# A change to a kernel

A Trainium2 kernel in raw Bass. Each change is traced through the code before it is run; then its result is given, and at the end why.

## The inputs

From the reference program:

~~~python
kernel_name = 'mk_vit_tower_d2_tok_img768_r4_24424e'
~~~

The reference program's inputs, by name, type and shape:

~~~text
x: float32 [64, 3, 64, 64]
L0_tok_ln_gamma: float32 [3840]
L0_tok_ln_beta: float32 [3840]
L0_tok_w: float32 [3840, 192]
L0_tok_b: float32 [192]
L0_attn_w_qkv: float32 [192, 576]
L0_attn_b_qkv: float32 [576]
L0_attn_scale: float32 [12]
L0_attn_w_proj: float32 [192, 192]
L0_attn_b_proj: float32 [192]
L0_ffn_gumbel_weights: float32 [3]
L0_ffn_n1l_g: float32 [192]
L0_ffn_n1l_b: float32 [192]
L0_ffn_n1s_g: float32 [192]
L0_ffn_n1s_b: float32 [192]
L0_ffn_w_qkv: float32 [192, 576]
L0_ffn_w_proj: float32 [192, 192]
L0_ffn_b_proj: float32 [192]
L0_ffn_n2l_g: float32 [192]
L0_ffn_n2l_b: float32 [192]
L0_ffn_n2s_g: float32 [192]
L0_ffn_n2s_b: float32 [192]
L0_ffn_w_fc1: float32 [192, 768]
L0_ffn_b_fc1: float32 [768]
L0_ffn_w_fc2: float32 [768, 192]
L0_ffn_b_fc2: float32 [192]
L1_attn_W_attn: float32 [576, 192]
L1_attn_W_out: float32 [192, 192]
L1_attn_lambda_q1: float32 [8]
L1_attn_lambda_k1: float32 [8]
L1_attn_lambda_q2: float32 [8]
L1_attn_lambda_k2: float32 [8]
L1_ffn_Wg: float32 [192, 4]
L1_ffn_bg: float32 [4]
L1_ffn_We: float32 [4, 192, 8]
L1_ffn_be: float32 [4, 8]
L1_ffn_W1: float32 [4, 8, 192, 768]
L1_ffn_b1: float32 [4, 8, 768]
L1_ffn_W2: float32 [4, 8, 768, 192]
L1_ffn_b2: float32 [4, 8, 192]
~~~

## The kernel

This version passes the check below. Parts that the changes do not touch are left out, as marked.

~~~python
from contextlib import ExitStack
import numpy as np
import concourse.bass as bass
from concourse import mybir
from concourse.alu_op_type import AluOpType as ALU
ACT = mybir.ActivationFunctionType
F32 = mybir.dt.float32
U32 = mybir.dt.uint32
I32 = mybir.dt.int32
F16 = mybir.dt.float16
AX_X = mybir.AxisListType.X
P = 128
B, NCH, IMG, PATCH = 64, 3, 64, 16
SIDE = IMG // PATCH
NTOK = SIDE * SIDE
TOK = B * NTOK
T = TOK // P
TB = P // NTOK
D = 192
HC = D // 2
H, HH, HD = 12, 6, 16
QUAD = 32
QB = QUAD // NTOK
QH = QUAD // HD
HALF = TOK // 2
IB = B // 2
HID = 768
MC = HID // P
NSH = 5
NF = NCH * ((PATCH + 2) ** 2 - 4)
FC, FP = 8, P
SQ = 32
ONPE = 4
BETAS, SQUARES, SQUARES_AT = 4, (5, 7), 256
NPATCH = PATCH * PATCH * NSH * NCH
KEEP = (D, D // 2, D // 3)
G, E, KG, KE = 4, 8, 2, 4
NE = G * E
EPS_LN, EPS_GATE = 1e-5, 1e-6
LAMBDA_INIT = 0.8 - 0.6 * float(np.exp(-0.3 * 12))
KSEL = KG * KE
SLOTS = TOK
W2N = MC * D + MC
AHEAD = 4
STAGE = 2
REST = D - P
W1N = HID + MC // 2 * P
ROWN = D + NE
MAXT = KSEL * T + NE
GROUPS = ((0, 4), (4, 8))
WEIGH = 4
FIRST = 16
CELL = E * E + E
PACK, PACKED = 3, (NE + 1) // 3
NEG = -1.0e30
def tower_order():
    return [
        ("tok", "T", 0), ("pixels", "T", (0, 6)), ("ln", "A", 0), ("put", "A", 0), ("xT", "A", 0), ("pixels", "T", (6, 8)), ("qk", "A", (0, 0)),
        ("tok", "T", 1), ("ln", "A", 1), ("qk", "A", (0, 1)), ("front", "A", (0, 0)), ("put", "A", 1), ("front", "A", (0, 1)), ("xT", "A", 1),
        ("back", "A", (0, 0)), ("qk", "A", (1, 0)), ("back", "A", (0, 1)), ("bias", "A", 0), ("V", "A", 0), ("av", "A", (0, 0)), ("V", "A", 1), ("gumbel", "B", 0), ("av", "A", (0, 1)),
        ("av", "A", (0, 2)), ("av", "A", (0, 3)), ("av", "A", (0, 4)), ("qk", "A", (1, 1)), ("av", "A", (0, 5)), ("ln", "z", 0),
        ("front", "A", (1, 0)), ("put", "z", 0), ("back", "A", (1, 0)), ("front", "A", (1, 1)), ("ln", "B", 0), ("back", "A", (1, 1)),
        ("put", "B", 0), ("av", "A", (1, 0)), ("xT", "B", 0), ("V", "B", 0), ("av", "A", (1, 1)), ("av", "A", (1, 2)), ("qk", "B", (0, 0)),
        ("qk", "B", (0, 1)), ("front", "B", (0, 0)), ("back", "B", (0, 0)), ("av", "A", (1, 3)), ("front", "B", (0, 1)), ("back", "B", (0, 1)),
        ("av", "A", (1, 4)), ("av", "B", (0, 0)), ("av", "A", (1, 5)), ("ln", "z", 1), ("av", "B", (0, 1)), ("put", "z", 1), ("ln", "B", 1),
        ("av", "B", (0, 2)), ("put", "B", 1), ("xT", "B", 1), ("av", "B", (0, 3)), ("av", "B", (0, 4)), ("qk", "B", (1, 0)), ("qk", "B", (1, 1)),
        ("front", "B", (1, 0)), ("av", "B", (0, 5)), ("ln", "M", 0), ("V", "B", 1), ("put", "M", 0), ("xT", "M", 0), ("back", "B", (1, 0)),
        ("lambda", "D", 0), ("front", "B", (1, 1)), ("back", "B", (1, 1)), ("fc1", "M", (0, 0, 3)), ("av", "B", (1, 0)), ("fc1", "M", (0, 1, 3)),
        ("av", "B", (1, 1)), ("fc2", "M", 0), ("fc2", "M", 1), ("ffn", "M", 0), ("ffn", "M", 1), ("fc2", "M", 2), ("ffn", "M", 2), ("fc2", "M", 3),
        ("av", "B", (1, 2)), ("ffn", "M", 3), ("av", "B", (1, 3)), ("ln", "D", 0), ("av", "B", (1, 4)), ("put", "D", 0), ("av", "B", (1, 5)),
        ("ln", "M", 1), ("put", "M", 1), ("xT", "D", 0), ("heads_in", "D", 0), ("xT", "M", 1), ("heads_in", "D", 1), ("fc1", "M", (1, 0, 2)),
        ("scores", "D", 0), ("probs", "D", 0), ("fc1", "M", (1, 0, 1)), ("heads_in", "D", 2), ("fc1", "M", (1, 0, 0)), ("scores", "D", 1),
        ("fc1", "M", (1, 1, 2)), ("heads_out", "D", 0), ("heads_proj", "D", 0), ("scores", "D", 2), ("heads_in", "D", 3), ("heads_add", "D", 0), ("fc1", "M", (1, 1, 1)),
        ("probs", "D", 1), ("probs", "D", 2), ("fc1", "M", (1, 1, 0)), ("scores", "D", 3),
        ("fc2", "M", 4), ("ffn", "M", 4), ("ln", "D", 1), ("heads_out", "D", 1), ("probs", "D", 3), ("put", "D", 1), ("xT", "D", 1), ("heads_proj", "D", 1),
        ("heads_in", "D", 4), ("heads_add", "D", 1), ("fc2", "M", 5), ("scores", "D", 4), ("ffn", "M", 5), ("ln", "D", 2), ("heads_out", "D", 2),
        ("probs", "D", 4), ("put", "D", 2), ("xT", "D", 2), ("heads_proj", "D", 2), ("heads_in", "D", 5), ("heads_add", "D", 2), ("fc2", "M", 6),
        ("scores", "D", 5), ("ffn", "M", 6), ("ln", "D", 3), ("heads_out", "D", 3), ("probs", "D", 5), ("put", "D", 3), ("xT", "D", 3),
        ("heads_proj", "D", 3), ("heads_in", "D", 6), ("heads_add", "D", 3), ("ln", "R", 0), ("fc2", "M", 7), ("scores", "D", 6), ("ffn", "M", 7),
        ("ln", "D", 4), ("heads_out", "D", 4), ("probs", "D", 6), ("put", "D", 4), ("xT", "D", 4), ("heads_proj", "D", 4),
        ("heads_in", "D", 7), ("heads_add", "D", 4), ("norm", "R", 0), ("scores", "D", 7), ("heads_out", "D", 5), ("heads_proj", "D", 5),
        ("heads_add", "D", 5), ("heads_out", "D", 6), ("heads_proj", "D", 6), ("probs", "D", 7), ("gates", "R", 0), ("heads_out", "D", 7),
        ("heads_proj", "D", 7), ("heads_add", "D", 6), ("heads_add", "D", 7), ("ln", "R", 1),
        ("cT", "R", 0), ("places", "R", 0), ("slots", "R", 0), ("norm", "R", 1), ("hot", "R", (0, 2)), ("gates", "R", 1), ("begin", "R", 0),
        ("rows", "R", (0, 2)), ("places", "R", 1), ("hot", "R", (2, 4)), ("rows", "R", (2, 4)), ("slots", "R", 1), ("counts", "R", 0),
        ("cT", "R", 1), ("rows", "R", (4, 8)), ("begin", "R", 1), ("table", "R", 0),
    ]
def pixel_layout():
    order = [(c, i, j) for c in range(NCH) for i in range(-1, PATCH + 1) for j in range(-1, PATCH + 1)
             if not (i in (-1, PATCH) and j in (-1, PATCH))]
    moves = [(0, 0), (0, -1), (0, 1), (-1, 0), (1, 0)]
    rows = np.full((NSH, FC * FP), -1, np.int64)
    for f, (c, i, j) in enumerate(order):
        for v, (di, dj) in enumerate(moves):
            pi, pj = i - di, j - dj
            if 0 <= pi < PATCH and 0 <= pj < PATCH:
                rows[v, f] = (pi * PATCH + pj) * NSH * NCH + v * NCH + c
    return order, rows
def attended(n, s):
    return tuple(4 * n + s - d if 0 <= s - d < 4 else None for d in range(3))
def group(L, n):
    return (n + 3, n + 4) if L == "D" and n else GROUPS[n]
def repeat(ap, axis, n):
    ap = ap.unsqueeze(axis)
    shape = list(ap.shape)
    shape[axis] = n
    return ap.broadcast_to(shape)
def vit_tower(nc, a, out):
    ctx = ExitStack()
    with ctx:
        def sb(name, shape, dtype=F32):
            return ctx.enter_context(nc.sbuf_tensor(name, shape, dtype))
        normed_rows = nc.dram_tensor("normed_rows", (TOK + P, ROWN), F32, kind="Internal").ap()
        sems = {}
        def sem(name):
            if name not in sems:
                sems[name] = ctx.enter_context(nc.semaphore(name))
            return sems[name]
        ident = sb("ident", [P, P])
        ones = sb("ones", [P, P])
        blockmask = sb("blockmask", [P, TB])
        headmask = sb("headmask", [HC, QH])
        selfmask = sb("selfmask", [HC, NTOK])
        tri = sb("tri", [P, E * E])
        fold = sb("fold", [FP, 2 * NSH * FC + FC])
        gamma5 = fold[:, 0:NSH * FC].rearrange("p (v c) -> p v c", v=NSH)
        beta5 = fold[:, NSH * FC:2 * NSH * FC].rearrange("p (v c) -> p v c", v=NSH)
        cnt = fold[:, 2 * NSH * FC:]
        cnt_wide = sb("cnt_wide", [FP, FC, SQ])
        square_rows = sb("square_rows", [P, TOK // 4])
        minus_half = sb("minus_half", [P, T])
        tokb = sb("tokb", [1, D])
        bias = {name: sb(f"bias_{name}", [P, D]) for name in ("A", "B", "M", "BS", "MS")}
        value_bias = sb("value_bias", [HC, 2, P])
        cols_sb = sb("cols_sb", [HC, 26])
        b1_sb = sb("b1_sb", [P, MC])
        gum = sb("gum", [P, 5])
        lamv = sb("lamv", [P, 4, 8])
        lam = sb("lam", [P, 8])
        headfac = sb("headfac", [P, 2, H])
        wab = sb("wab", [P, 2 * 2 * 3 * D])
        weights = {L: wab[0:HC, n * 6 * D:(n + 1) * 6 * D].rearrange("p (k n) -> p k n", k=2) for n, L in enumerate("AB")}
        weights["D"] = sb("wqkvD", [HC, 2, 3 * D])
        wout = {L: sb(f"wout{L}", [HC, 2, D]) for L in "ABS"}
        wout["D"] = sb("woutD", [P, 2, D])
        w1_space = sb("w1_space", [P, 2 * HID])
        w1 = w1_space[0:HC, :].rearrange("p (k m) -> p k m", k=2)
        w2_space = sb("w2_space", [P, W2N])
        w2 = w2_space[:, 0:MC * D].rearrange("p (m d) -> p m d", m=MC)
        w2small = sb("w2small", [P, MC * sum(KEEP)])
        w2s = [w2small[:, MC * sum(KEEP[:i]):MC * sum(KEEP[:i + 1])].rearrange("p (m n) -> p m n", m=MC) for i in range(3)]
        slot1 = sb("slot1", [P, NE])
        prefix = sb("prefix", [P, P])
        steps = sb("steps", [P, T - 1])
        slots_u = sb("slots_u", [P, T, KSEL], U32)
        picks = sb("picks", [P, T, KSEL])
        picks_rows = sb("picks_rows", [P, T, KSEL], F16)
        iota_wide = sb("iota_wide", [P, P, KSEL], F16)
        iota = sb("iota", [P, P])
        less_tok = sb("less_tok", [P, T])
        row_hot = sb("row_hot", [P, T, P, KSEL], F16)
        table_u = sb("table_u", [P, MAXT + 8], U32)
        starts = sb("starts", [P, NE + 2], I32)
        packed = sb("packed", [1, 2, PACKED], I32)
        landed = sb("landed", [1, P], I32)
        first_f = sb("first_f", [P, NE + 1])
        parity = sb("parity", [1, P], I32)
        number_u = sb("number_u", [P, 2], U32)
        fetch_u = sb("fetch_u", [P, 2], U32)
        wr = sb("wr", [HC, 2, G + NE])
        route = sb("route", [P, G + NE])
        b2all = sb("b2all", [NE, D])
        h = sb("h", [P, T, D])
        zx = sb("zx", [P, 2 * T * D])
        z = zx[:, 0:T * D].rearrange("p (t d) -> p t d", t=T)
        xn = zx[:, T * D:2 * T * D].rearrange("p (t d) -> p t d", t=T)
        tile_hot = zx[:].bitcast(F16).rearrange("p (s a) -> p s a", a=MAXT)
        v_space = sb("v_space", [P, T * D + FC])
        V = v_space[:, 0:T * D].rearrange("p (t d) -> p t d", t=T)
        xT = sb("xT", [HC, 2, TOK])
        oT = sb("oT", [HC, 2, 2, P])
        oT_heads = sb("oT_heads", [P, 2, 2, P])
        stats = sb("stats", [P, T, 6])
        mv = sb("mv", [P, T, 2])
        rstd = sb("rstd", [P, T])
        numbers = sb("numbers", [P, T + 1])
        tokst = sb("tokst", [P, T, 4])
        tmpt = sb("tmpt", [P, 2, D])
        colsum = sb("colsum", [P, D])
        cbias = sb("cbias", [P, D])
        smx = sb("smx", [HC, 2, IB])
        ssum = sb("ssum", [HC, 2, IB])
        srec = sb("srec", [HC, 2, IB])
        arena = sb("arena", [P, 24320])
        at = [0]
        def view(parts, n):
            v = arena[0:parts, at[0]:at[0] + n]
            at[0] += n
            return v
        w5 = view(FP, NSH * FC * D).rearrange("p (c v n) -> p c v n", c=FC, v=NSH)
        xf, xsq = [], []
        for n in range(2):
            xf.append(view(FP, FC * HALF).rearrange("p (c t) -> p c t", c=FC))
            xsq.append(view(FP, FC * HALF).rearrange("p (c t) -> p c t", c=FC))
        weff = v_space[0:FP, :].rearrange("p (c n) -> p c n", c=FC)
        foldsum = z[0:FP, 0, :]
        betasum = z[0:FP, 1, :]
        beta_rows = z[:, 2, :]
        beta_wide = zx[0:FP, T * D:T * D + ONPE * FC * SQ].rearrange("p (v c m) -> p v c m", v=ONPE, c=FC)
        at[0] = 0
        qD = view(P, T * D).rearrange("p (t n) -> p t n", t=T)
        prodS = [view(P, H * H * HD) for _ in range(2)]
        prodV = [view(P, H * H * HD) for _ in range(2)]
        scD = [view(P, 2 * H * H) for _ in range(3)]
        mxD = [view(P, 2 * H) for _ in range(3)]
        peff = [view(P, H * H) for _ in range(2)]
        behind_heads = at[0]
        qbd, prob, spread_v, qk = [], [], [], []
        for n in range(2):
            at[0] = n * behind_heads
            qbd += [view(HC, IB * QUAD).rearrange("p (b h i) -> p b h i", b=IB, h=QH) for _ in range(2)]
            prob.append(view(HC, 2 * HALF).rearrange("p (f x) -> p f x", f=2))
            spread_v.append(view(P, T // 2 * H * QUAD).rearrange("p (t h q x) -> p t h q x", t=T // 2, h=H // 2, q=2))
            qk.append(view(HC, 4 * HALF).rearrange("p (o x) -> p o x", o=4))
            if n == 0:
                hT_large = view(P, MC * HALF).rearrange("p (m t) -> p m t", m=MC)
                assert at[0] <= behind_heads
        ptbd = [view(P, H * P).rearrange("p (h b i) -> p h b i", h=H, b=TB) for _ in range(3)]
        behind_attention = at[0]
        at[0] = behind_heads
        hT = [view(P, MC * HALF).rearrange("p (m t) -> p m t", m=MC) for _ in range(3)] + [hT_large]
# ... lines 232 to 268 left out
        def gview(which, part):
            return gparts[which, part]
        bank = [ctx.enter_context(nc.psum_tensor(f"bank{i}", [P, 512], F32)) for i in range(8)]
# ... lines 272 to 275 left out
        def use(b, *key):
            uses[key] = (b, used[b])
            used[b] += 1
        def claim(*key):
            b, k = uses[key]
            if k:
                nc.tensor.wait_ge(free[b], k)
            return bank[b]
        def filled(eng, *key):
            b, k = uses[key]
            eng.wait_ge(full[b], k + 1)
            return bank[b]
        def was_read(eng, *key):
            b, k = uses[key]
            eng.wait_ge(free[b], k + 1)
        def full_of(*key):
            return full[uses[key][0]]
        def free_of(*key):
            return free[uses[key][0]]
        ORDER = tower_order()
        def plan(step, L, n):
            if step == "tok" and n == 0:
                for t in range(T):
                    use(t, "tok", t)
            elif step == "xT":
                for k in range(2):
                    use((k if n == 0 or L != "D" else 2 if n < 4 else 0), L, "xT", n, k)
            elif step == "qk":
                half, f = n
                for o in (f, 2 + f):
                    use(2 + o // 2, L, "qk", half, o)
            elif step == "V":
                for t in range(4 * n, 4 * n + 4):
                    use(t % 2, L, "V", t)
            elif step == "front":
                half, f = n
                use(2 + f, L, "score", half, f)
            elif step == "av":
                t, q, p = attended(*n)
                if t is not None:
# ... lines 316 to 320 left out
                if p is not None:
                    use(7, L, "proj", p)
            elif step == "bias":
                use(7, "bias")
            elif step == "fc1":
                half, part, i = n
# ... lines 327 to 330 left out
            elif step == "heads_in":
                use(4 + n % 2, L, "qk", n)
                use(6, L, "V", n)
            elif step == "heads_out":
# ... lines 335 to 358 left out
        def load(eng, lot, dst, src):
            lots[lot] = lots.get(lot, 0) + 16
            eng.dma_start(dst, src).then_inc(sem(f"in_{lot}"), 16)
        LOT = {"fold": 16, "const": 16 * 4, "late": 16 * 6, "A": 16 * 2, "B": 16 * 2, "D": 16 * 2, "mlp": 16 * 2, "small": 16 * 10, "tokb": 16,
               "route": 16 * 2}
        def loaded(eng, lot):
            eng.wait_ge(sem(f"in_{lot}"), LOT[lot])
        halves = "(k p) n -> p k n"
        def load_expert(eng, u, e):
            one = bass.ds(e, 1)
            eng.dma_start(mo_w1[u], a["moe_w1"][one].rearrange("o p n -> p (o n)")).then_inc(sem(f"in_expert{u}"), 16)
            eng.dma_start(mo_w2[u], a["moe_w2"][one].rearrange("o p n -> p (o n)")).then_inc(sem(f"in_expert{u}"), 16)
        def expert_start(eng, e, least):
            return eng.value_load(starts[0:1, bass.ds(e, 1)], min_val=least, max_val=MAXT)
        block = ctx.enter_context(nc.Block())
        @block.sync
        def _(sp):
# ... lines 376 to 392 left out
            for L in "ABM":
                load(sp, "small", bias[L][:], a[f"bias{L}"].broadcast_to([P, D]))
            load(sp, "small", b2all[:], a["moe_b2"])
            load(sp, "small", route[:], a["route"].broadcast_to([P, G + NE]))
# ... lines 397 to 421 left out
        COL = {"bqkA": 0, "n1l": 4, "n1s": 8, "n2l": 12, "n2s": 16, "scaleA": 20, "bvA": 22}
        @block.gpsimd
        def _(pool):
            step = [0]
            def link(ins):
                step[0] += 1
                ins.then_inc(sem("pool_step"), 1)
                pool.wait_ge(sem("pool_step"), step[0])
# ... lines 430 to 433 left out
            def widen_count():
                loaded(pool, "fold")
                nc.gpsimd.tensor_copy(cnt_wide[:], repeat(cnt, 2, SQ)).then_inc(sem("cnt_widened"), 1)
            def tok_rstd(n):
                s = slice(4 * n, 4 * n + 4)
                pool.wait_ge(sem("tokvar"), n + 1)
                nc.gpsimd.tensor_tensor(out=tokst[:, s, 3:4].rearrange("p t o -> p (t o)"), in0=tokst[:, s, 2:3].rearrange("p t o -> p (t o)"), in1=minus_half[:, s],
                                        op=ALU.pow).then_inc(sem("tokrstd"), 1)
            def gumbel():
                loaded(pool, "small")
                loaded(pool, "B")
# ... lines 445 to 447 left out
                def times(dst, src, g, p0, p1):
                    link(nc.gpsimd.tensor_scalar(out=dst, in0=src, scalar1=gum[p0:p1, g:g + 1], scalar2=None, op0=ALU.mult))
# ... lines 450 to 453 left out
                for L in "BM":
                    for c0, c1, g in ((0, KEEP[2], 4), (KEEP[2], KEEP[1], 3), (KEEP[1], D, 0)):
                        times(bias[L + "S"][:, c0:c1], bias[L][:, c0:c1], g, 0, P)
                for i in range(3):
                    nc.gpsimd.tensor_scalar(out=w2s[i][:], in0=w2[:, :, 0:KEEP[i]], scalar1=gum[:, i:i + 1], scalar2=None, op0=ALU.mult).then_inc(sem("small_weights"), 1)
            ln = [0]
            def ln_rstd(L, n):
                s = slice(*group(L, n))
                ln[0] += 1
                pool.wait_ge(sem("ln_stats"), ln[0])
                link(nc.gpsimd.tensor_scalar(out=rstd[:, s], in0=mv[:, s, 1:2].rearrange("p t o -> p (t o)"), scalar1=EPS_LN, scalar2=None, op0=ALU.add))
                nc.gpsimd.tensor_tensor(out=rstd[:, s], in0=rstd[:, s], in1=minus_half[:, s], op=ALU.pow).then_inc(sem("ln_rstd"), 1)
            def clear_values(n):
                for t in range(*GROUPS[n]):
                    filled(pool, "tok", t)
                nc.gpsimd.memset(spread_v[n], 0.0).then_inc(sem("values_clear"), 1)
            def add_bias(L, n):
                if n == 0:
                    loaded(pool, "small")
                if L == "A":
                    pool.wait_ge(sem("bias_made"), 1)
                by = bias[L + "S"] if L in "BM" and n else bias[L]
                res = h if L == "A" else z
                for t in range(4 * n, 4 * n + 4):
                    pool.wait_ge(sem(f"normed_{L}"), t + 1)
                    nc.gpsimd.tensor_tensor(out=res[:, t, :], in0=res[:, t, :], in1=by[:], op=ALU.add).then_inc(sem(f"biased_{L}"), 1)
            def weigh(t):
                pool.wait_ge(sem("D_probs"), t + 1)
                was_read(pool, "D", "V", t)
                if t >= 2:
                    pool.wait_ge(full_of("D", "oT", t - 2), uses["D", "oT", t - 2][1] + 1)
                p = peff[t % 2].rearrange("p (a b) -> p b a", a=H)
                v = V[:, t, :].rearrange("p (b x) -> p b x", x=HD)
                o = prodV[t % 2].rearrange("p (b a x) -> p b a x", a=H, x=HD)
                for b in range(0, H, H // WEIGH):
                    s = slice(b, b + H // WEIGH)
                    nc.gpsimd.tensor_tensor(out=o[:, s], in0=repeat(p[:, s], 3, HD), in1=repeat(v[:, s], 2, H), op=ALU.mult).then_inc(sem("D_weighed"), 1)
            def zero_rows():
                was_read(pool, "fc2", T - 1)
                nc.gpsimd.memset(cmpa[:, 0:4 * G * CELL], 0.0).then_inc(sem("compare_clear"), 1)
                nc.gpsimd.memset(padrow, 0.0).then_inc(sem("pad_ready"), 1)
            widen_count()
            for step_name, L, n in ORDER:
                if step_name == "tok":
                    tok_rstd(n)
                elif step_name == "xT" and L == "A":
                    clear_values(n)
                    if n == 1:
                        loaded(pool, "late")
                        nc.gpsimd.tensor_copy(iota_wide[:], repeat(iota[:], 2, KSEL)).then_inc(sem("iota_widened"), 1)
                elif step_name == "ln":
                    ln_rstd(L, n)
                    if L == "R" and n == 0:
                        zero_rows()
                elif step_name == "put" and L in "BM":
                    add_bias(L, n)
                elif step_name == "V" and L == "A":
                    add_bias(L, n)
                elif step_name == "gumbel":
                    gumbel()
                elif step_name == "probs":
                    weigh(n)
# ... lines 516 to 568 left out
        def _(act):
            def square(n, c0, c1):
                for c in range(c0, c1):
                    act.wait_ge(sem(f"in_later{c}" if n else f"in_pixels{c}"), 16)
                    nc.scalar.activation(xsq[n][:, c], xf[n][:, c], ACT.Square).then_inc(sem("squares"), 1)
            def store_squares(n):
                act.wait_ge(sem("square_sums"), n + 1)
                nc.scalar.activation(square_rows[:, n * P:(n + 1) * P], bank[SQUARES[n]][:, SQUARES_AT:SQUARES_AT + P], ACT.Copy).then_inc(sem("square_rows"), 1)
# ... lines 577 to 584 left out
            AFFINE = {"A": None, "B": (COL["n1l"], COL["n1s"]), "M": (COL["n2l"], COL["n2s"]), "D": None}
            def transposed(L, n):
                t0, t1 = group(L, n)
                for k in range(2):
# ... lines 589 to 595 left out
                    if AFFINE[L]:
                        c = AFFINE[L][n] + k
                        ins = nc.scalar.activation(dst, ps[0:HC, :], ACT.Identity, scale=cols_sb[:, c:c + 1], bias=cols_sb[:, c + 2:c + 3])
                    else:
                        ins = nc.scalar.activation(dst, ps[0:HC, :], ACT.Copy)
                    ins.then_inc(free_of(L, "xT", n, k), 1)
            def transposed_rows(t0, t1):
                for t in range(t0, t1):
                    ps = filled(act, "R", "xT", t)
                    nc.scalar.activation(xT[:, :, t * P:(t + 1) * P], ps[0:HC, 0:2 * P].rearrange("p (k x) -> p k x", k=2), ACT.Copy).then_inc(free_of("R", "xT", t), 1)
            def gate_exps(g):
                act.wait_ge(sem("gate_shifted"), 2 * g + 1)
                nc.scalar.activation(gview("E", "d"), gview("E", "d"), ACT.Exp).then_inc(sem("gate_exp"), 1)
                act.wait_ge(sem("gate_shifted"), 2 * g + 2)
                nc.scalar.activation(gview("G", "d"), gview("G", "d"), ACT.Exp).then_inc(sem("gate_exp"), 1)
            def number_rows(t0, t1):
                for t in range(t0, t1):
                    act.wait_ge(sem("row_hot"), t + 1)
                    hot = row_hot[:, t, :, :].rearrange("p x k -> p (x k)")
                    nc.scalar.activation(hot, hot, ACT.Copy, scale=less_tok[:, t:t + 1]).then_inc(sem("row_numbers"), 1)
            def chosen_columns(t0, t1):
                ps = filled(act, "cT", t0)
                nc.scalar.activation(cT[:, t0:t1, :].rearrange("p t x -> p (t x)"), ps[0:NE, 0:(t1 - t0) * P], ACT.Copy).then_inc(free_of("cT", t0), 1)
            def sums_begin(t0, t1):
                for t in range(t0, t1, 2):
                    ps = filled(act, "y0", t)
                    nc.scalar.activation(y[:, t:t + 2, :].rearrange("p t d -> p (t d)"), ps[:, 0:2 * D], ACT.Copy).then_inc(free_of("y0", t), 1)
            def store_qk(L, n, f):
                for o in (f, 2 + f):
                    ps = filled(act, L, "qk", n, o)
                    if L == "A":
                        ins = nc.scalar.activation(qk[n][:, o, :], ps[0:HC, :], ACT.Identity, bias=cols_sb[:, COL["bqkA"] + o:COL["bqkA"] + o + 1])
                    else:
                        ins = nc.scalar.activation(qk[n][:, o, :], ps[0:HC, :], ACT.Copy)
                    ins.then_inc(free_of(L, "qk", n, o), 1)
            def store_v(L, n):
                for t in range(4 * n, 4 * n + 4):
                    ps = filled(act, L, "V", t)
                    v = ps[:, 0:D].rearrange("p (h q x) -> p h q x", q=2, x=HD)
                    if L == "A" and t == 4 * n:
                        act.wait_ge(sem("values_clear"), n + 1)
                    nc.scalar.activation(spread_v[n][:, t - 4 * n, :, 0, 0:HD], v[:, :, 0, :], ACT.Copy)
                    nc.scalar.activation(spread_v[n][:, t - 4 * n, :, 1, HD:2 * HD], v[:, :, 1, :], ACT.Copy).then_inc(free_of(L, "V", t), 1)
            def exps(L, n, f):
                if L == "A":
                    act.wait_ge(sem("A_shifted"), 2 * n + f + 1)
                else:
                    was_read(act, L, "score", n, f)
                p = prob[n][:, f, :]
                nc.scalar.activation(p, p, ACT.Exp, scale={"A": 1.0, "B": HD ** -0.5}[L]).then_inc(sem(f"{L}_exp"), 1)
            def attend(L, n, s):
                _, q, _ = attended(n, s)
                if q is not None:
                    ps = filled(act, L, "oT", q)
                    k = turn[L, q]
                    if k >= 2:
                        act.wait_ge(full_of(*by_turn[k - 2][:1], "proj", by_turn[k - 2][1]), uses[by_turn[k - 2][0], "proj", by_turn[k - 2][1]][1] + 1)
                    nc.scalar.activation(oT[:, k % 2, :, :].rearrange("p k x -> p (k x)"), ps[0:HC, 0:2 * P], ACT.Copy).then_inc(free_of(L, "oT", q), 1)
            def widen_bias():
                c = COL["bvA"]
                for k in range(2):
                    nc.scalar.activation(value_bias[:, k, :], ones[0:HC, :], ACT.Copy, scale=cols_sb[:, c + k:c + k + 1]).then_inc(sem("bias_wide"), 1)
            def hidden(n, part, i):
                for m in range(3 * part, 3 * part + 3):
                    ps = filled(act, "fc1", i, m)
                    nc.scalar.activation(hT[i][:, m, :], ps[:, :], ACT.Gelu, bias=b1_sb[:, m:m + 1]).then_inc(free_of("fc1", i, m), 1)
            def store_qv(t):
                ps = filled(act, "D", "qk", t)
                nc.scalar.activation(qD[:, t, :], ps[:, 0:D], ACT.Copy).then_inc(sem("D_queries"), 1)
                ps = filled(act, "D", "V", t)
                nc.scalar.activation(V[:, t, :], ps[:, 0:D], ACT.Copy).then_inc(free_of("D", "V", t), 1)
            def head_exps(t):
                act.wait_ge(sem("D_shifted"), t + 1)
                nc.scalar.activation(scD[t % 3], scD[t % 3], ACT.Exp, scale=(HD // 2) ** -0.5).then_inc(sem("D_exp"), 1)
            def store_heads(q):
                ps = filled(act, "D", "oT", q)
                if q >= 2:
                    act.wait_ge(full_of("D", "proj", q - 2), uses["D", "proj", q - 2][1] + 1)
                nc.scalar.activation(oT_heads[:, q % 2, :, :].rearrange("p k x -> p (k x)"), ps[:, 0:2 * P], ACT.Copy).then_inc(free_of("D", "oT", q), 1)
            loaded(act, "small")
            act.wait_ge(sem("ones_set"), 2)
            for step_name, L, n in ORDER:
                if step_name == "tok" and n == 1:
                    store_squares(1)
                elif step_name == "xT":
                    transposed(L, n)
                elif step_name == "qk":
                    store_qk(L, *n)
                elif step_name == "V":
                    store_v(L, n)
                elif step_name == "bias":
                    widen_bias()
                elif step_name == "front":
                    exps(L, *n)
                elif step_name == "av":
                    attend(L, *n)
                elif step_name == "fc1":
# ... lines 693 to 712 left out
            def expert(e, first, end):
                u = e % AHEAD
                if e and e + AHEAD - 1 < NE:
                    act.wait_ge(full[0], first + moe_base[0])
                    load_expert(act, (u + AHEAD - 1) % AHEAD, e + AHEAD - 1)
                b1 = mo_w2[u][:, MC * D:W2N]
                act.wait_ge(sem(f"in_expert{u}"), 32 * (e // AHEAD + 1))
                with act.Fori(first, end) as i:
                    act.wait_ge(full[0], i + moe_base[0])
                    for m in range(MC):
                        act.wait_ge(full[2 + m], i + (moe_base[2 + m] + 1))
                        nc.scalar.activation(mo_hT[:, m, :], bank[2 + m][:, 0:P], ACT.Gelu, bias=b1[:, m:m + 1]).then_inc(free[2 + m], 1)
            act.wait_ge(sem("table_ready"), 1)
            first, end = expert_start(act, 0, 0), expert_start(act, 1, 1)
# ... lines 727 to 731 left out
        def _(dve):
            step = [0]
            def link(ins):
                step[0] += 1
                ins.then_inc(sem("dve_step"), 1)
                dve.wait_ge(sem("dve_step"), step[0])
# ... lines 738 to 740 left out
            def beta_part(c):
                if c:
                    dve.wait_ge(sem("beta_step"), c)
                    ins = stt(out=betasum, in0=w5[:, c, ONPE, :], scalar=beta5[:, ONPE, c:c + 1], in1=betasum, op0=ALU.mult, op1=ALU.add)
                else:
                    ins = ts(out=betasum, in0=w5[:, c, ONPE, :], scalar1=beta5[:, ONPE, c:c + 1], scalar2=None, op0=ALU.mult)
                ins.then_inc(sem("beta_step"), 1)
            def fold_part(c):
                dve.wait_ge(sem("weff"), c + 1)
                if c:
                    dve.wait_ge(sem("fold_step"), c)
                    ins = tt(out=foldsum, in0=foldsum, in1=weff[:, c, 0:D], op=ALU.add)
                else:
                    ins = nc.vector.tensor_copy(foldsum, weff[:, c, 0:D])
                ins.then_inc(sem("fold_step"), 1)
# ... lines 756 to 772 left out
            def tokenize(n):
                if n == 0:
                    filled(dve, "tok", 0)
                    filled(dve, "tok", 1)
                    nc.vector.tensor_copy(cbias[:], bank[0][:, 256:256 + D])
                    link(nc.vector.tensor_copy(colsum[:], bank[1][:, 256:256 + D]))
                s = slice(4 * n, 4 * n + 4)
                for t in range(4 * n, 4 * n + 4):
                    ps = filled(dve, "tok", t)
                    ins = nc.vector.tensor_copy(tokst[:, t, 0:2], ps[:, D:D + 2])
                link(ins)
# ... lines 784 to 788 left out
                for t in range(4 * n, 4 * n + 5):
                    if t < 4 * n + 4:
                        ps = bank[uses["tok", t][0]]
                        stt(out=tmpt[:, t % 2, :], in0=colsum[:], scalar=tokst[:, t, 0:1], in1=ps[:, 0:D], op0=ALU.mult, op1=ALU.subtract).then_inc(free_of("tok", t), 1)
                    if t > 4 * n:
                        q = t - 1
                        was_read(dve, "tok", q)
                        link(stt(out=h[:, q, :], in0=tmpt[:, q % 2, :], scalar=tokst[:, q, 3:4], in1=cbias[:], op0=ALU.mult, op1=ALU.add))
            ln = {}
            def ln_stats(L, n):
                src = h if L == "R" else STREAMS[L][0]
# ... lines 800 to 814 left out
                ins.then_inc(sem("ln_stats"), 1)
                ln[L, n] = len(ln) + 1
            STREAMS = {"A": (h, xn), "z": (h, z), "B": (z, xn), "M": (z, xn), "D": (h, xn)}
            def layernorm(L, n):
                src, dst = STREAMS[L]
                dve.wait_ge(sem("ln_rstd"), ln[L, n])
                for t in range(*group(L, n)):
                    ts(out=dst[:, t, :], in0=src[:, t, :], scalar1=mv[:, t, 0:1], scalar2=rstd[:, t:t + 1],
                       op0=ALU.subtract, op1=ALU.mult).then_inc(sem(f"normed_{L}"), 1)
            def spread(L, n, f):
                was_read(dve, L, "qk", n, f)
                for hh in range(QH):
                    ins = ts(out=qbd[2 * n + f][:, :, hh, :], in0=qk[n][:, f, :].rearrange("p (b i) -> p b i", i=NTOK),
                             scalar1=headmask[:, hh:hh + 1], scalar2=None, op0=ALU.mult)
                ins.then_inc(sem(f"{L}_spread"), 1)
            def softmax_front(L, n, f):
                ps = filled(dve, L, "score", n, f)
                sc = ps[0:HC, :].rearrange("p (b j) -> p b j", j=NTOK)
                p = prob[n][:, f, :].rearrange("p (b j) -> p b j", j=NTOK)
                if L == "A":
                    stt(out=p, in0=sc, scalar=cols_sb[:, COL["scaleA"] + f:COL["scaleA"] + f + 1], in1=repeat(selfmask[:], 1, IB), op0=ALU.mult, op1=ALU.add).then_inc(free_of(L, "score", n, f), 1)
                    was_read(dve, L, "score", n, f)
                    sc = p
                link(nc.vector.reduce_max(smx[:, f, :], sc, AX_X))
                tt(out=p, in0=sc, in1=repeat(smx[:, f, :], 2, NTOK), op=ALU.subtract).then_inc(sem("A_shifted") if L == "A" else free_of(L, "score", n, f), 1)
            def softmax_back(L, n, f):
                p = prob[n][:, f, :].rearrange("p (b j) -> p b j", j=NTOK)
                dve.wait_ge(sem(f"{L}_exp"), 2 * n + f + 1)
                link(nc.vector.reduce_sum(ssum[:, f, :], p, AX_X))
                link(nc.vector.reciprocal(srec[:, f, :], ssum[:, f, :]))
                tt(out=p, in0=p, in1=repeat(srec[:, f, :], 2, NTOK), op=ALU.mult).then_inc(sem(f"{L}_probs"), 1)
# ... lines 846 to 860 left out
            def add_ffn(t):
                dve.wait_ge(sem("biased_M"), t + 1)
                ps = filled(dve, "fc2", t)
                tt(out=z[:, t, :], in0=ps[:, 0:D], in1=z[:, t, :], op=ALU.add).then_inc(free_of("fc2", t), 1)
                was_read(dve, "fc2", t)
                link(tt(out=h[:, t, :], in0=z[:, t, :], in1=h[:, t, :], op=ALU.add))
# ... lines 867 to 906 left out
            def top_gates(which, R, n, order):
                chosen, d, mx = gview(which, "sel"), gview(which, "d"), gview(which, "mx")
                dve.wait_ge(sem("gate_exp"), order)
                link(tt(out=d, in0=d, in1=chosen, op=ALU.mult))
                link(nc.vector.reduce_sum(mx, d, AX_X))
                link(nc.vector.reciprocal(mx, mx))
                link(tt(out=d, in0=d, in1=repeat(mx, 2, n), op=ALU.mult))
                link(stt(out=d, in0=d, scalar=EPS_GATE, in1=d, op0=ALU.is_ge, op1=ALU.mult))
            def normalize_rows(n):
                dve.wait_ge(sem("ln_rstd"), ln["R", n])
                for t in range(*GROUPS[n]):
                    ts(out=xrow[:, t, 0:D], in0=h[:, t, :], scalar1=mv[:, t, 0:1], scalar2=rstd[:, t:t + 1],
                       op0=ALU.subtract, op1=ALU.mult).then_inc(sem("normed_R"), 1)
            def gates(g, t0, t1):
                R = t1 - t0
# ... lines 922 to 943 left out
            def slots(g, t0, t1):
                R = t1 - t0
# ... lines 946 to 956 left out
            def rows_hot(t0, t1):
                dve.wait_ge(sem("iota_widened"), 1)
                for t in range(t0, t1):
                    tt(out=row_hot[:, t, :, :], in0=iota_wide[:], in1=repeat(picks_rows[:, t, :], 1, P), op=ALU.is_equal).then_inc(sem("row_hot"), 1)
            def choose(t0, t1):
                for t in range(t0, t1):
                    ins = nc.vector.max(out=top8[:, t, :], in_=key[:, t, :])
                link(ins)
                link(ts(out=slots_u[:, t0:t1, :], in0=top8[:, t0:t1, :], scalar1=1.0, scalar2=None, op0=ALU.subtract))
# ... lines 966 to 985 left out
            def number_tokens(part, c0, c1):
                ps = filled(dve, "table", part)
                link(ts(out=padding[:, c0:c1], in0=ps[:, 0:c1 - c0], scalar1=0.0, scalar2=numbers[:, 0:1], op0=ALU.is_equal, op1=ALU.mult))
                stt(out=table_u[:, c0:c1], in0=ps[:, 0:c1 - c0], scalar=float(TOK), in1=padding[:, c0:c1], op0=ALU.add, op1=ALU.add).then_inc(free_of("table", part), 1)
                was_read(dve, "table", part)
# ... lines 991 to 1005 left out
            def head_scores(t):
                dve.wait_ge(sem("D_queries"), t + 1)
                ps = filled(dve, "D", "qk", t)
                q = qD[:, t, :].rearrange("p (h x) -> p h x", h=H)
                k = ps[:, D:2 * D].rearrange("p (h x) -> p h x", h=H)
                pr = prodS[t % 2].rearrange("p (a b x) -> p a b x", a=H, b=H)
                tt(out=pr, in0=repeat(k, 1, H), in1=repeat(q, 2, H), op=ALU.mult).then_inc(free_of("D", "qk", t), 1)
                was_read(dve, "D", "qk", t)
                sc, mx = scD[t % 3], mxD[t % 3]
                link(nc.vector.reduce_sum(sc.rearrange("p (s y) -> p y s", s=2), prodS[t % 2].rearrange("p (y s x) -> p y s x", s=2, x=HD // 2), AX_X))
# ... lines 1016 to 1018 left out
            def head_probs(q):
                sc, mx = scD[q % 3], mxD[q % 3]
                sc3 = sc.rearrange("p (s x) -> p s x", x=H)
                dve.wait_ge(sem("D_exp"), q + 1)
                link(nc.vector.reduce_sum(mx, sc3, AX_X))
                link(nc.vector.reciprocal(mx, mx))
                link(tt(out=mx, in0=mx, in1=headfac[:].rearrange("p s h -> p (s h)"), op=ALU.mult))
                link(tt(out=sc3, in0=sc3, in1=repeat(mx, 2, H), op=ALU.mult))
                if q >= 2:
                    dve.wait_ge(sem("D_weighed"), WEIGH * (q - 1))
                tt(out=peff[q % 2], in0=sc[:, 0:H * H], in1=sc[:, H * H:2 * H * H], op=ALU.add).then_inc(sem("D_probs"), 1)
            def add_heads(q):
                ps = filled(dve, "D", "proj", q)
                tt(out=h[:, q, :], in0=ps[:, 0:D], in1=h[:, q, :], op=ALU.add).then_inc(free_of("D", "proj", q), 1)
            for step_name, L, n in ORDER:
                if step_name == "tok":
                    tokenize(n)
                elif step_name == "ln":
                    ln_stats(L, n)
                elif step_name == "put":
                    layernorm(L, n)
                elif step_name == "qk":
                    loaded(dve, "small")
                    spread(L, *n)
                elif step_name == "bias":
                    loaded(dve, "small")
                    ps = filled(dve, "bias")
                    tt(out=bias["A"][:], in0=ps[:, 0:D], in1=bias["A"][:], op=ALU.add).then_inc(free_of("bias"), 1)
                    was_read(dve, "bias")
                    dve.sem_inc(sem("bias_made"), 1)
                elif step_name == "front":
                    softmax_front(L, *n)
                elif step_name == "back":
                    softmax_back(L, *n)
                elif step_name == "av":
                    attend(L, *n)
                elif step_name == "ffn":
# ... lines 1056 to 1085 left out
            def stage_rows(i):
                dve.wait_ge(sem("rows_in"), i * 16 + 16)
                dve.wait_ge(full[1], i + moe_base[1])
                nc.vector.tensor_copy(mo_gates[:, bass.ds(i % 4 * NE, NE)], mo_stage[:, bass.ds(i % STAGE * ROWN + D, NE)])
                nc.vector.tensor_copy(mo_x[:, D:2 * P], mo_stage[:, bass.ds(i % STAGE * ROWN + P, REST)])
                nc.vector.tensor_copy(mo_x[:, 0:D], mo_stage[:, bass.ds(i % STAGE * ROWN, D)]).then_inc(sem("rows_staged"), 1)
            def take_columns(i):
                dve.wait_ge(full[1], i + (moe_base[1] + 1))
                nc.vector.tensor_copy(mo_xT.rearrange("p k t -> p (k t)"), bank[1][:, 0:2 * P]).then_inc(free[1], 1)
# ... lines 1095 to 1119 left out
        def _(pe):
            mm = nc.tensor.matmul
            pe.wait_ge(sem("ones_set"), 2)
            def tokens(n, c):
                pe.wait_ge(sem("weff"), c + 1)
                pe.wait_ge(sem(f"in_later{c}" if n else f"in_pixels{c}"), 16)
                for t in range(*GROUPS[n]):
                    ps = claim("tok", t) if c == 0 else bank[t]
                    at = (t - 4 * n) * P
                    mm(ps[:, 0:D + 1], xf[n][:, c, at:at + P], weff[:, c, :], start=(c == 0), stop=(c == FC - 1))
            def squares(n, c):
                pe.wait_ge(sem("squares"), squared[n, c])
                for q in range(4):
                    ins = mm(bank[SQUARES[n]][q * SQ:(q + 1) * SQ, SQUARES_AT:SQUARES_AT + P], cnt_wide[:, c, :], xsq[n][:, c, q * P:(q + 1) * P],
                             start=(n == 0 and c == 0), stop=(c == FC - 1), skip_group_check=True)
                if c == FC - 1:
                    ins.then_inc(sem("square_sums"), 1)
            squared = {(0, c): c + 1 for c in range(FC)} | {(1, c): FC + c + 1 for c in range(FC)}
            def betas(c):
                pe.wait_ge(sem(f"in_filters{c}"), 16)
                for v in range(ONPE):
                    ins = mm(bank[BETAS][v * SQ:(v + 1) * SQ, 0:D], beta_wide[:, v, c, :], w5[:, c, v, :], start=(c == 0), stop=(c == FC - 1), skip_group_check=True)
                if c == FC - 1:
                    ins.then_inc(sem("beta_sums"), 1)
            def square_columns(n):
                pe.wait_ge(sem("square_rows"), n + 1)
                for t in range(*GROUPS[n]):
                    q = (t - 4 * n) * SQ
                    mm(bank[t][:, D + 1:D + 2], square_rows[q:q + 1, n * P:(n + 1) * P], ones[q:q + 1, 0:1], start=False, stop=True, skip_group_check=True).then_inc(full_of("tok", t), 1)
            def tokenize():
                pe.wait_ge(sem("means_column"), 1)
# ... lines 1151 to 1165 left out
            def later_pixels(c0, c1):
                for c in range(c0, c1):
                    tokens(1, c)
                    squares(1, c)
                if c1 == FC:
                    loaded(pe, "const")
            def transposes(L, n):
                t0, t1 = group(L, n)
                for k in range(2):
                    ps = bank[uses[L, "xT", n, k][0]] if k and t1 - t0 == 1 else claim(L, "xT", n, k)
                    for t in range(t0, t1):
                        j = k if t1 - t0 == 1 else t - t0
                        if k == 0:
                            pe.wait_ge(sem(f"normed_{L}"), t + 1)
                        ins = nc.tensor.transpose(ps[0:HC, j * P:(j + 1) * P], xn[:, t, k * HC:(k + 1) * HC], ident[:])
                    ins.then_inc(full_of(L, "xT", n, k), 1)
            def queries_keys(L, n, f):
                W = weights[L]
                loaded(pe, L)
                for k in range(2):
                    was_read(pe, L, "xT", n, k)
                for o in (f, 2 + f):
                    ps = claim(L, "qk", n, o)
                    for k in range(2):
                        ins = mm(ps[0:HC, :], W[:, k, o * HC:(o + 1) * HC], xT[:, k, n * HALF:(n + 1) * HALF], start=(k == 0), stop=(k == 1))
                    ins.then_inc(full_of(L, "qk", n, o), 1)
            def values(L, n):
                W = weights[L]
                loaded(pe, L)
                for k in range(2):
                    was_read(pe, L, "xT", n, k)
                for t in range(4 * n, 4 * n + 4):
                    ps = claim(L, "V", t)
                    for k in range(2):
                        ins = mm(ps[:, 0:D], xT[:, k, t * P:(t + 1) * P], W[:, k, 2 * D:3 * D], start=(k == 0), stop=(k == 1))
                    ins.then_inc(full_of(L, "V", t), 1)
            def scores(L, n, f):
                pe.wait_ge(sem(f"{L}_spread"), 2 * n + f + 1)
                was_read(pe, L, "qk", n, 2 + f)
                ps = claim(L, "score", n, f)
                for b in range(IB):
                    for r in range(0, HC, QUAD):
                        ins = mm(ps[r:r + QUAD, b * NTOK:(b + 1) * NTOK], qbd[2 * n + f][r:r + QUAD, b, :, :].rearrange("p h i -> p (h i)"),
                                 qk[n][r:r + QUAD, 2 + f, b * NTOK:(b + 1) * NTOK], start=True, stop=True)
                ins.then_inc(full_of(L, "score", n, f), 1)
            def attend(L, n, s):
# ... lines 1212 to 1236 left out
            def make_bias():
                loaded(pe, "A")
                pe.wait_ge(sem("bias_wide"), 2)
                ps = claim("bias")
                for k in range(2):
                    ins = mm(ps[:, 0:D], value_bias[:, k, :], wout["A"][:, k, :], start=(k == 0), stop=(k == 1))
                ins.then_inc(full_of("bias"), 1)
            def hidden(n, part, i):
                for k in range(2):
                    was_read(pe, "M", "xT", n, k)
                if n == 0:
                    loaded(pe, "mlp")
                p0, p1, ks = ((0, HC, (1,)), (KEEP[2], KEEP[1], (0,)), (0, KEEP[2], (0,)), (0, HC, (0, 1)))[i]
                for m in range(3 * part, 3 * part + 3):
                    ps = claim("fc1", i, m)
                    for k in ks:
                        ins = mm(ps[:, :], w1[p0:p1, k, m * P:(m + 1) * P], xT[p0:p1, k, n * HALF:(n + 1) * HALF], start=(i >= 2 and k == 0), stop=(k == ks[-1]), skip_group_check=(i < 2))
                    ins.then_inc(full_of("fc1", i, m), 1)
# ... lines 1255 to 1269 left out
            def heads_in(t):
                loaded(pe, "D")
                W = weights["D"]
                for k in range(2):
                    was_read(pe, "D", "xT", max(t - 3, 0), k)
                for name, c0, c1 in (("qk", 0, 2 * D), ("V", 2 * D, 3 * D)):
                    ps = claim("D", name, t)
                    for k in range(2):
                        ins = mm(ps[:, 0:c1 - c0], xT[:, k, t * P:(t + 1) * P], W[:, k, c0:c1], start=(k == 0), stop=(k == 1))
                    ins.then_inc(full_of("D", name, t), 1)
            def heads_out(q):
                pe.wait_ge(sem("D_weighed"), WEIGH * (q + 1))
                ps = claim("D", "oT", q)
                for b in range(H):
                    mm(ps[:, 0:P], prodV[q % 2][:, b * D:b * D + P], ident[:], start=(b == 0), stop=(b == H - 1))
                for b in range(H):
                    r = b % 2 * REST
                    ins = mm(ps[r:r + REST, P:2 * P], prodV[q % 2][:, b * D + P:(b + 1) * D], ident[:], start=(b < 2), stop=(b >= H - 2))
                ins.then_inc(full_of("D", "oT", q), 1)
            def heads_proj(q):
                was_read(pe, "D", "oT", q)
                ps = claim("D", "proj", q)
                for k in range(2):
                    ins = mm(ps[:, 0:D], oT_heads[:, q % 2, k, :], wout["D"][:, k, :], start=(k == 0), stop=(k == 1))
                ins.then_inc(full_of("D", "proj", q), 1)
# ... lines 1295 to 1309 left out
            def places(g, t0, t1):
                if g == 0:
                    loaded(pe, "late")
                pe.wait_ge(sem("chosen"), g + 1)
                ps = claim("place", g)
                mm(ps[:, 0:(t1 - t0) * NE], ones[:], earlier[:, t0:t1, :], start=True, stop=False)
                mm(ps[:, 0:(t1 - t0) * NE], prefix[:], sel[:, t0:t1, :], start=False, stop=True).then_inc(full_of("place", g), 1)
            def chosen_columns(t0, t1):
                pe.wait_ge(sem("chosen"), GROUPS.index((t0, t1)) + 1)
                ps = claim("cT", t0)
                for t in range(t0, t1):
                    ins = nc.tensor.transpose(ps[0:NE, (t - t0) * P:(t - t0 + 1) * P], xrow[:, t, D:ROWN], ident[:])
                ins.then_inc(full_of("cT", t0), 1)
            def sums_begin(t0, t1):
                was_read(pe, "cT", t0)
                for t in range(t0, t1, 2):
                    ps = claim("y0", t)
                    for q in range(2):
                        was_read(pe, "D", "proj", t + q)
                    mm(ps[:, 0:2 * D], ident[:], h[:, t:t + 2, :].rearrange("p t d -> p (t d)"), start=True, stop=False)
                    for q in range(2):
                        ins = mm(ps[:, q * D:(q + 1) * D], cT[:, t + q, :], b2all[:], start=False, stop=(q == 1))
                    ins.then_inc(full_of("y0", t), 1)
            def three_starts(j):
                return pe.value_load(packed[0:1, 1, j:j + 1], min_val=0, max_val=MAXT * (P * P + P + 1))
            for step_name, L, n in ORDER:
                if step_name == "tok" and n == 0:
                    tokenize()
                elif step_name == "pixels":
                    later_pixels(*n)
                elif step_name == "tok":
                    square_columns(1)
                elif step_name == "xT":
                    transposes(L, n)
                elif step_name == "qk":
                    queries_keys(L, *n)
                elif step_name == "V":
                    values(L, n)
                elif step_name == "bias":
                    make_bias()
                elif step_name == "front":
                    scores(L, *n)
                elif step_name == "av":
                    attend(L, *n)
                elif step_name == "fc1":
# ... lines 1355 to 1391 left out
            def transpose_rows(i):
                pe.wait_ge(sem("rows_staged"), i + 1)
                for k in range(2):
                    ins = nc.tensor.transpose(bank[1][:, k * P:(k + 1) * P], mo_x[:, k * P:(k + 1) * P], ident[:])
                ins.then_inc(full[1], 1)
            held += [three_starts(j) for j in range(8, PACKED)]
            def tile_start(e):
                v = held[e // PACK]
                return pe.snap(v % P if e % PACK == 0 else v // P % P if e % PACK == 1 else v // (P * P))
# ... lines 1401 to 1429 left out
def kernel(**inputs):
# ... lines 1431 to 1440 left out
    def by_shift(a):
        a = np.concatenate([a, np.zeros((1,) + a.shape[1:], a.dtype)])
        return a[rows]
    w5 = by_shift(i["L0_tok_w"]).reshape(NSH, FC, FP, D).transpose(1, 2, 0, 3)
    arr = {
# ... lines 1446 to 1453 left out
        "woutD": np.stack([i["L1_attn_W_out"].T[:P], np.tile(i["L1_attn_W_out"].T[P:], (2, 1))], 1),
# ... lines 1455 to 1469 left out
    arr["iota"] = np.tile(np.arange(P, dtype=f32)[None], (P, 1))
    arr["slot1"] = np.tile((np.arange(NE) * SLOTS + 1.0).astype(f32)[None], (P, 1))
    arr["prefix"] = (np.arange(P)[:, None] < np.arange(P)[None, :]).astype(f32)
    arr["steps"] = np.tile((np.arange(1, T) * P).astype(f32)[None], (P, 1))
    arr["tri"] = np.tile(np.where(np.arange(E)[None, :] < np.arange(E)[:, None], 0.0, np.finfo(f32).tiny).astype(f32).reshape(1, E * E), (P, 1))
    arr["tokb"] = i["L0_tok_b"][None]
    for name, b in (("A", i["L0_attn_b_proj"]), ("B", i["L0_ffn_b_proj"]), ("M", i["L0_ffn_b_fc2"])):
        arr[f"bias{name}"] = b[None]
    arr["route"] = np.concatenate([i["L1_ffn_bg"], i["L1_ffn_be"].reshape(NE)])[None]
    colv = np.zeros((HC, 26), f32)
# ... lines 1480 to 1488 left out
    aps = {k: nc.dram_tensor(f"in_{k}_dram", arrays[f"in_{k}_dram"].shape, F32, kind="ExternalInput").ap() for k in arr}
    out = nc.dram_tensor("out_0_dram", (TOK + P, D), F32, kind="ExternalOutput").ap()
# ... lines 1491 to 1494 left out
~~~

## The check

Each version is built for the chip and then run in the instruction-level simulator with its race detector on. The run must end, and the outputs must be finite and agree with the reference within bounds. A version can fail by a data race, a semaphore race, a deadlock, NaN or inf, wrong values, a read of memory that it has not written, or a refusal by the build. The simulator fills memory that was never written with NaN and refuses most reads of bytes that still belong to an earlier tile.

## Change 1, to the kernel above

~~~diff
--- before.py
+++ after.py
@@ -56,9 +56,9 @@
 def tower_order():
     return [
         ("tok", "T", 0), ("pixels", "T", (0, 6)), ("ln", "A", 0), ("put", "A", 0), ("xT", "A", 0), ("pixels", "T", (6, 8)), ("qk", "A", (0, 0)),
-        ("tok", "T", 1), ("ln", "A", 1), ("qk", "A", (0, 1)), ("front", "A", (0, 0)), ("put", "A", 1), ("front", "A", (0, 1)), ("xT", "A", 1),
-        ("back", "A", (0, 0)), ("qk", "A", (1, 0)), ("back", "A", (0, 1)), ("bias", "A", 0), ("V", "A", 0), ("av", "A", (0, 0)), ("V", "A", 1), ("gumbel", "B", 0), ("av", "A", (0, 1)),
-        ("av", "A", (0, 2)), ("av", "A", (0, 3)), ("av", "A", (0, 4)), ("qk", "A", (1, 1)), ("av", "A", (0, 5)), ("ln", "z", 0),
+        ("qk", "A", (0, 1)), ("front", "A", (0, 0)), ("front", "A", (0, 1)), ("back", "A", (0, 0)), ("tok", "T", 1), ("V", "A", 0), ("bias", "A", 0),
+        ("back", "A", (0, 1)), ("ln", "A", 1), ("av", "A", (0, 0)), ("put", "A", 1), ("av", "A", (0, 1)), ("xT", "A", 1), ("V", "A", 1),
+        ("gumbel", "B", 0), ("av", "A", (0, 2)), ("qk", "A", (1, 0)), ("av", "A", (0, 3)), ("av", "A", (0, 4)), ("qk", "A", (1, 1)), ("av", "A", (0, 5)), ("ln", "z", 0),
         ("front", "A", (1, 0)), ("put", "z", 0), ("back", "A", (1, 0)), ("front", "A", (1, 1)), ("ln", "B", 0), ("back", "A", (1, 1)),
         ("put", "B", 0), ("av", "A", (1, 0)), ("xT", "B", 0), ("V", "B", 0), ("av", "A", (1, 1)), ("av", "A", (1, 2)), ("qk", "B", (0, 0)),
         ("qk", "B", (0, 1)), ("front", "B", (0, 0)), ("back", "B", (0, 0)), ("av", "A", (1, 3)), ("front", "B", (0, 1)), ("back", "B", (0, 1)),
~~~

### Trace

1. The diff has one hunk, in `tower_order`.
 - `("tok","T",1)` moves behind `qk (0,1)`, both half-0 `front`s and `back (0,0)`. It touches banks 4–7, `square_rows`, `tokst`, `h[4..7]`.
 - `V A 0` moves before `bias`: banks 0/1 and 7, `spread_v[0]`, `bias_made`, `biased_A`.
 - `back (0,1)` and `ln A 1` follow `bias`; `put A 1`, `xT A 1`, `V A 1` fall among `av (0,0)`, `(0,1)`.
 - `gumbel` and `qk (1,0)` sit around `av (0,2)`.

2. Arena aliasing. `w5` is 5·8·192 = 7680 columns; `xf[0]` 7680–11776, `xsq[0]` to 15872, `xf[1]` to 19968, `xsq[1]` to 24064. Half 0 takes `qbd` 0–2048, `prob[0]` to 3072, `spread_v[0]` to 4608, `qk[0]` to 6656. Does early half-0 work overwrite live second-half pixels? It stays inside `w5`. PE's `betas` precede `qk`, `tokens(0,c)` waits `pe.wait_ge(sem("weff"), c + 1)` up to 8, and PE waits `beta_step` of `FC` for DVE's `beta_part`, so the readers of `w5` are behind the results of tok 0–3 and the first `qk` result. Closed.

3. Half 1 starts at behind_heads = 1536+4608+4608+864+72+288 = 11976: `spread_v[1]` 15048–16584, `qk[1]` to 18632, `ptbd` 18632–23240, over `xsq[0]`, `xf[1]`, `xsq[1]`. `clear_values(1)` waits `filled(pool, "tok", t)` for 4..7, which `square_columns(1)` signals after the last `tokens` and `squares` on PE, where matmuls complete in order. `qk (1,0)` and every `av` still come after `tok 1`. No overlap of live data.

4. Banks 2 and 3. Order in bank 2: tok 2, qk o=0, qk o=1, score 0, later qk (1,0) o=0. Bank 3: tok 3, o=2, o=3, score 1, later o=2. `plan` numbers these from the same `ORDER`, and `claim` waits `free[b]` for that number. The relative order is as before, so counts match.

5. Banks 0 and 1. Bank 0 becomes tok 0, xT(0,0), V0, V2, xT(1,0), V4, V6. `claim` for xT(1,0) therefore waits free[0] ≥ 4, reached by tok 0, xT(0,0), V0, V2. ACT frees V0 and V2 in `store_v` without needing xT(1). This is met.

6. Bank 7: tok 7, then bias, then proj from `av (0,2)`. The squares columns 256–383 of bank 7 are outside `claim`. Could `make_bias` clash with ACT's `store_squares(1)`? `square_columns(1)` on PE waits `square_rows` ≥ 2, set by that very read, and precedes `make_bias`. The `claim("bias")` wait, free[7] ≥ 1, adds DVE's read of tok 7.

7. Does the delayed `tok 1` form a cycle? PE waits `square_rows` 2; ACT must first finish `exps(0,0)` and `exps(0,1)`, needing `A_shifted` 1 and 2; DVE gives both in the `front`s before `tok 1`, from scores PE issued earlier. DVE's `back (0,0)` needs `A_exp` 1 only. Pool's `tok_rstd(1)` follows only `clear_values(0)`. No cycle.

8. Swapping V and bias: Pool now enters `add_bias("A",0)` and waits `bias_made` 1 before `ln_rstd("A",1)`. DVE reaches `bias` after `tok 1` and before `ln A 1`, so it does not need that `ln_rstd` yet. PE's `make_bias` needs `bias_wide` 2 from ACT after `store_v("A",0)`, which needs `values_clear` 1, set at `xT A 0`. PE's V2 needs V0 freed, which ACT does. The chain ends.

9. Pool continues `ln_rstd`, `clear_values(1)`, `add_bias("A",1)`. DVE's `put A 1` waits `ln_rstd` 2; ACT's `store_v("A",1)` waits `values_clear` 2; `add_bias` waits `normed_A` up to 8, already issued at `put A 1`. First proj at `av (0,2)` comes after the half-0 bias. The `ln` order, and so its counters, is unchanged.

10. First reads of constants: `selfmask` is now read at `front` before DVE's `tok 1`. Does a wait go missing? Its load is in a left-out line. The `score` DVE waits for follows PE's `loaded(pe, "const")` at `pixels (6,8)`, and DVE itself does `loaded(dve, "small")` at `qk`. `cols_sb` is likewise read after that wait. Nothing printed ties `selfmask` to another lot.

11. DVE neighbours: `softmax_back` links its chain, `tokenize` links writes to `h`, and `bias` ends with `was_read`; none of the new adjacencies reads an unwaited result. `attend`, `plan`'s av banks, `gumbel` and part of `tokenize` are left out; `av` steps keep their mutual order.

12. Forecast: a pass. The riskiest access is half-0 attention in the arena while `xf[1]`/`xsq[1]` are still being consumed, closed by the layout ending at 6656 inside `w5`. The residual risk lies in left-out waits of `attend` and `tokenize`.

Verdict before the run: it passes the check (chance of passing: 87 in 100).

### Result

The version passed the check. It also gave the right result on a Trainium2 chip.

## Why change 1 passed

A near version deadlocked:

~~~text
DeadlockException: Deadlock detected!
simulate(): machine quiescent with 14 timeline(s) still parked — deadlock:
  Core 0: DVE waits for PE, PE waits for DVE.
  The program has branches, so an instruction said to be still to come may never run.
  Core 0: DVE is stuck at I-2670 (TensorTensor, kernel.py:1046): bank7_full (Sem107) is 0 and must be >= 2. PE I-4197 (Matmult, kernel.py:1242) would add 1, but comes 1 instruction after I-4196, where PE is stuck; 57 more instructions would add to it.
[cut]
~~~

From that version to this one:

~~~diff
--- before.py
+++ after.py
@@ -57,5 +57,5 @@
     return [
         ("tok", "T", 0), ("pixels", "T", (0, 6)), ("ln", "A", 0), ("put", "A", 0), ("xT", "A", 0), ("pixels", "T", (6, 8)), ("qk", "A", (0, 0)),
-        ("qk", "A", (0, 1)), ("front", "A", (0, 0)), ("front", "A", (0, 1)), ("bias", "A", 0), ("V", "A", 0), ("back", "A", (0, 0)), ("tok", "T", 1),
+        ("qk", "A", (0, 1)), ("front", "A", (0, 0)), ("front", "A", (0, 1)), ("back", "A", (0, 0)), ("tok", "T", 1), ("V", "A", 0), ("bias", "A", 0),
         ("back", "A", (0, 1)), ("ln", "A", 1), ("av", "A", (0, 0)), ("put", "A", 1), ("av", "A", (0, 1)), ("xT", "A", 1), ("V", "A", 1),
         ("gumbel", "B", 0), ("av", "A", (0, 2)), ("qk", "A", (1, 0)), ("av", "A", (0, 3)), ("av", "A", (0, 4)), ("qk", "A", (1, 1)), ("av", "A", (0, 5)), ("ln", "z", 0),
~~~

The easiest place to break is bank 7. `plan` numbers the `tok` uses of all eight banks at `("tok","T",0)`, so tok 7 is use 0 of bank 7 and `bias` is use 1. In `make_bias`, `ps = claim("bias")` therefore waits for `free[7]` of 1. That increment comes only from DVE reading tok 7 in `tokenize(1)`. On DVE, the `bias` branch waits in `ps = filled(dve, "bias")` for `full[7]` of 2.

The passing order puts `("tok","T",1)` before `("bias","A",0)`, so PE signals tok 7 before it comes to `make_bias`, and DVE frees tok 7 before it waits in its own `bias`. `("V","A",0)` between them adds no dependence back on `bias` for PE or ACT.

The near version put `bias` before `tok 1`. Its message fits exactly: DVE is at a TensorTensor with bank7_full 0 and 2 needed, and PE is held one instruction before the Matmult that would add 1. The pair is the two matmuls of `make_bias`. PE waits for tok 7 to be freed, while DVE's `tokenize(1)` stands behind its own `bias`. PE's `square_columns(1)`, which would give the first increment, also stands behind `make_bias`.

The deciding rule is the code's use numbering together with each engine's program order; the message confirms it. The near version on a chip: not run.

The trace in hindsight. The forecast was right. Step 6 named the deciding wait, `free[7]` of 1 from DVE's read of tok 7, and step 8 said DVE reaches `bias` after `tok 1`; the two were never joined, and step 12 put the risk in the arena instead.

Step 1 "fall among `av (0,0)`, `(0,1)`": only `put A 1` does; `xT A 1` and `V A 1` follow `av (0,1)`. Step 7 "follows only `clear_values(0)`": `widen_count`, `tok_rstd(0)` and `ln_rstd("A",0)` precede too. Step 11 "`bias` ends with `was_read`": it ends with `dve.sem_inc(sem("bias_made"), 1)`.

The banks and arena sums recount correctly. Step 2's `betas` order, step 10's `selfmask` lot and step 11's `attend` rested on left-out lines; the pass shows no fault there in the simulator, and the chip result was also right.

To carry over. When steps of a shared order list are moved, check for each PSUM bank that the step whose read frees the previous use still precedes, on the reading engine, that engine's wait for the next use.
